# A change to a kernel

A Trainium2 kernel in raw Bass. Each change is traced through the code before it is run; then its result is given, and at the end why.

## The inputs

The reference program's inputs, by name, type and shape:

~~~text
x: float32 [8, 256, 256]
ctx_2048: float32 [8, 1601, 256]
mask_BxS2_bk0: bool [8, 1601]
L0_xattn_wq: float32 [256, 2048]
L0_xattn_wk: float32 [256, 512]
L0_xattn_wv: float32 [256, 512]
L0_xattn_wo: float32 [2048, 256]
L0_xattn_wk_ctx: float32 [256, 512]
L0_xattn_wv_ctx: float32 [256, 512]
L0_xattn_q_norm_w: float32 [128]
L0_xattn_k_norm_w: float32 [128]
L0_ffn_gate: float32 [8, 256]
L0_ffn_expert_bias: float32 [8]
L0_ffn_w1: float32 [8, 128, 256]
L0_ffn_w2: float32 [8, 256, 128]
L0_ffn_w3: float32 [8, 128, 256]
L0_ffn_shared_w1: float32 [128, 256]
L0_ffn_shared_w2: float32 [256, 128]
L0_ffn_shared_w3: float32 [128, 256]
L1_ffn_router_w: float32 [256, 8]
L1_ffn_gate_w: float32 [8, 256, 512]
L1_ffn_up_w: float32 [8, 256, 512]
L1_ffn_down_w: float32 [8, 512, 256]
~~~

## The kernel

This version passes the check below. Parts that the changes do not touch are left out, as marked.

~~~python
from contextlib import ExitStack
import concourse.bass as bass
from concourse import mybir
F32 = mybir.dt.float32
F32R = mybir.dt.float32r
BF16 = mybir.dt.bfloat16
U32 = mybir.dt.uint32
U8 = mybir.dt.uint8
ALU = mybir.AluOpType
ACT = mybir.ActivationFunctionType
AX = mybir.AxisListType
P = 128
B, L, D = 8, 256, 256
T = 1601
NH, NKV, HD = 16, 4, 128
GRP = NH // NKV
DC = D // P
TOK = B * L
NT = TOK // P
# ... lines 20 to 28 left out
E0, H0 = 8, 128
# ... lines 30 to 35 stand in the diff
        return ctx.enter_context(nc.sbuf_tensor(name, shape, dt))
    def psum(name, shape, dt=F32):
        return ctx.enter_context(nc.psum_tensor(name, shape, dt))
    def sem(name):
        sems.append(ctx.enter_context(nc.semaphore(name)))
        return sems[-1]
# ... lines 42 to 57 left out
NORM_TILES = 4
NORM_PARTS = NT // NORM_TILES
def norm_memory(sb, sem, name):
    return (sb(name + "_stats", [P, NT, 6]), sb(name + "_var_eps", [P, NT]),
            sem(name + "_stats_ready"), sem(name + "_var_ready"), sem(name + "_eps_added"), sem(name + "_rstd_ready"))
def norm_mean_var(nc, dve, x_sb, mean_var, memory, part):
    stats, _, stats_ready, var_ready, _, _ = memory
    tiles = range(part * NORM_TILES, (part + 1) * NORM_TILES)
    for t in tiles:
        nc.vector.bn_stats(stats[:, t, :], x_sb[:, t, :]).then_inc(stats_ready, 1)
    for t in tiles:
        dve.wait_ge(stats_ready, t + 1)
        nc.vector.bn_aggr(mean_var[:, t, :], stats[:, t, :]).then_inc(var_ready, 1)
def norm_rstd(nc, pool, mean_var, rstd, half, memory, part):
    _, var_eps, _, var_ready, eps_added, rstd_ready = memory
    tiles = slice(part * NORM_TILES, (part + 1) * NORM_TILES)
    pool.wait_ge(var_ready, (part + 1) * NORM_TILES)
    nc.gpsimd.tensor_scalar(var_eps[:, tiles], mean_var[:, tiles, 1], LN_EPS, 1.0, ALU.add, ALU.mult).then_inc(eps_added, 1)
    pool.wait_ge(eps_added, part + 1)
    nc.gpsimd.tensor_tensor(rstd[:, tiles], var_eps[:, tiles], half[:, 0:NORM_TILES], ALU.pow).then_inc(rstd_ready, 1)
GRAN = 1 + NKV
W1 = (2 * NKV + NH) * HD
LN_EPS, RMS_EPS = 1e-5, 1e-6
# ... lines 81 to 85 left out
    sb, _, sem = scope(ctx, nc)
# ... lines 87 to 90 left out
def self_projections(nc, x_sb, x_dram, const_loads, consts_loaded, w_dram, rope_dram, qw_dram, kw_dram, q_dram, k_dram, v_dram,
                     ctx_t_dram, ctx_w_dram, ctx_operands, mean_var, rstd, half, half_made, ident, ident_dram, sq_sum):
    wq_d, wk_d, wv_d = w_dram
    w2_hi, w2_lo, c_raw, c_hi, c_lo, c_loaded, c_hi_done, c_lo_done, w2_lo_done, _ = ctx_operands
    with ExitStack() as ctx:
        sb, psum, sem = scope(ctx, nc)
        stats = sb("stats1", [P, NT, 6])
        var_eps = sb("var_eps1", [P, NT])
# ... lines 99 to 105 left out
        xn = sb("xn1", [P, 2, D])
# ... lines 107 to 112 left out
        RB = 4
# ... lines 114 to 120 left out
        ps_t = psum("ps_t1", [P, 512])
# ... lines 122 to 125 left out
        WPIECES = W1 // 512
        x_loaded = [sem(f"x_loaded{n}") for n in range(X_PARTS)]
        w_loaded = [sem(f"w1_loaded{j}") for j in range(WPIECES)]
        ident_loaded, tab_loaded, w2_loaded = sem("ident_loaded"), sem("tab_loaded"), sem("w2_loaded")
        stats_ready, var_ready, eps_added, rstd_ready = sem("stats1s"), sem("var1s"), sem("eps1s"), sem("rstd1s")
        w_hi_done, w_lo_done, w2_hi_done = sem("w1_hi_done"), [sem(f"w1_lo_done{j}") for j in range(WPIECES)], sem("w2_hi_done")
        table_ready = sem("table_ready")
        xn_ready, xt_ready = sem("xn1_ready"), sem("xt1_ready")
# ... lines 134 to 261 left out
                def measure(t):
                    if t % X_TILES == 0:
                        dve.wait_ge(x_loaded[t // X_TILES], 16)
                    nc.vector.bn_stats(stats[:, t, :], x_sb[:, t, :]).then_inc(stats_ready, 1)
                    dve.wait_ge(stats_ready, t + 1)
                    nc.vector.bn_aggr(mean_var[:, t, :], stats[:, t, :]).then_inc(var_ready, 1)
# ... lines 268 to 290 left out
                def turn(g):
                    t, j, f = rotated(g)
                    tt = t % QT
                    which = 0 if j == 0 else 1
                    if j == 0:
                        dve.wait_ge(rms_done, t + 1)
                        if t >= 1:
                            dve.wait_ge(turned, 3 * (g - GRAN + 1))
                        nc.vector.tensor_tensor(normed[:, :].rearrange("p (h d) -> p h d", h=NKV),
                                                ps_p[:, 0, :].rearrange("p (h d) -> p h d", h=NKV),
                                                k_rms[:, t, :].unsqueeze(2).to_broadcast([P, NKV, HD]), ALU.mult).then_inc(normed_done, 1)
                        dve.wait_ge(normed_done, t + 1)
                        made = normed[:, :]
                    else:
                        dve.wait_ge(square_done, 3 * (f + 1))
                        made = ps_p[:, j, :]
                    if g >= RB:
                        dve.wait_ge(roped_done, g - RB + 1)
                    src = made.rearrange("p (h s d) -> p h s d", h=GRP, s=2)
                    dst = by_sin[:, g % RB, :].rearrange("p (h s d) -> p h s d", h=GRP, s=2)
                    for s in range(2):
                        sines = table[:, which, 1, tt, s * (HD // 2):(s + 1) * (HD // 2)]
                        nc.vector.tensor_tensor(dst[:, :, s, :], src[:, :, 1 - s, :],
                                                sines.unsqueeze(1).to_broadcast([P, GRP, HD // 2]), ALU.mult).then_inc(turned, 1)
                    nc.vector.tensor_tensor(by_cos[:, g % RB, :].rearrange("p (h d) -> p h d", h=GRP), made.rearrange("p (h d) -> p h d", h=GRP),
                                            table[:, which, 0, tt, :].unsqueeze(1).to_broadcast([P, GRP, HD]), ALU.mult).then_inc(turned, 1)
# ... lines 317 to 462 left out
    _, _, _, kq_loaded, v_loaded, wo_hi, wo_lo, first, (kq_hi, kq_lo, vv_hi, vv_lo) = operands[:9]
    w_hi, w_lo, c_raw, c_hi, c_lo, c_loaded, c_hi_done, c_lo_done, w_lo_done, _ = ctx_operands
# ... lines 465 to 468 left out
        sb, psum, sem = scope(ctx, nc)
# ... lines 470 to 482 left out
        ps_t = psum("ps_t2", [P, 2, 512])
# ... lines 484 to 755 left out
PC = 512
# ... lines 757 to 767 left out
    sb, _, sem = scope(ctx, nc)
# ... lines 769 to 788 left out
    raw_q, raw_k, _, kq_loaded = operands[:4]
# ... lines 790 to 794 left out
    _, _, raw_v, _, v_loaded = operands[:5]
    sp.dma_start(raw_v[:, :], v_dram[bass.ds(it, 1)].rearrange("a p k n -> p (a k n)")).then_inc(v_loaded, 16)
def attention(nc, q_dram, k_dram, v_dram, r_dram, x_sb, ident, ident_bf, mask_bf, ctx_operands, operands):
    _, _, _, kq_loaded, v_loaded, wo_hi, wo_lo, first, (kq_hi, kq_lo, vv_hi, vv_lo), _, q_scaled = operands
    with ExitStack() as ctx:
        sb, psum, sem = scope(ctx, nc)
        second = [sb(f"{name}_{part}1", shape, F32R) for name, shape in OPERANDS for part in ("hi", "lo")]
        q_hi, q_lo, k_hi, k_lo, v_hi, v_lo = zip(first, second)
        w2_hi, w2_lo, _, c_hi, c_lo = ctx_operands[:5]
# ... lines 804 to 811 left out
        ps_s = psum("ps_s", [P, 4, PC])
        ps_t = psum("ps_t", [P, 2, PC])
        ps_o = psum("ps_o", [P, 2, PC])
        scores_ready = sem("scores_ready")
        max_ready = sem("max_ready")
# ... lines 817 to 1162 left out
def moe_two_of_eight(nc, x_sb, norm_next, gate_dram, bias_dram, w1_dram, w3_dram, w2_dram, sw1_dram, sw3_dram, sw2_dram,
                     mean_var, rstd, half, ident, ident_bf, iota):
    with ExitStack() as ctx:
        sb, psum, sem = scope(ctx, nc)
        N = GT * P
        norm = norm_memory(sb, sem, "norm2")
# ... lines 1169 to 1173 left out
        xn = sb("xn4", [P, NT, D])
        xt = sb("xt4", [P, DC, TOK])
        score = sb("score4", [P, NT, E0])
        biased = sb("biased4", [P, NT, E0])
        best = sb("best4", [P, NT, 8])
        best_at = sb("best_at4", [P, NT, 8], U32)
# ... lines 1180 to 1198 left out
        score_exp = sb("score_exp4", [P, NT, E0])
        score_den = sb("score_den4", [P, NT, E0])
# ... lines 1201 to 1208 left out
        w_loaded = [sem(f"w4_loaded{e}") for e in range(E0)]
        sw_loaded, gate_loaded = sem("sw4_loaded"), sem("gate4_loaded")
        w_cast = sem("w4_cast")
        xn_ready, xt_ready, xt_copied = sem("xn4s"), sem("xt4s"), sem("xt4_copied")
        logits, score_exps, score_dens, scored, added = sem("logits4"), sem("score_exp4s"), sem("score_den4s"), sem("scored4"), sem("biased4s")
        maxed, indexed, idx_f = sem("best4s"), sem("best4_at"), sem("chosen4_at")
# ... lines 1215 to 1221 left out
        shared_done, summed, x_added = sem("shared4"), sem("summed4"), sem("x4_added")
        PAIRS = NT // 2
        with nc.Block() as block:
# ... lines 1225 to 1319 left out
                def choose():
                    dve.wait_ge(score_exps, 1)
                    nc.vector.tensor_scalar(score_den[:, :, :], score_exp[:, :, :], 1.0, None, ALU.add).then_inc(score_dens, 1)
                    dve.wait_ge(score_dens, 1)
                    nc.vector.reciprocal(score[:, :, :], score_den[:, :, :]).then_inc(scored, 1)
                    dve.wait_ge(scored, 1)
                    nc.vector.tensor_tensor(biased[:, :, :], score[:, :, :], bias[:, :].unsqueeze(1).to_broadcast([P, NT, E0]), ALU.add).then_inc(added, 1)
                    dve.wait_ge(added, 1)
                    for t in range(NT):
                        nc.vector.max(best[:, t, :], biased[:, t, :]).then_inc(maxed, 1)
                    dve.wait_ge(maxed, NT)
                    for t in range(NT):
                        nc.vector.max_index(best_at[:, t, :], best[:, t, :], biased[:, t, :]).then_inc(indexed, 1)
                    dve.wait_ge(indexed, NT)
                    nc.vector.tensor_copy(chosen_at[:, :, :], best_at[:, :, 0:2]).then_inc(idx_f, 1)
                    dve.wait_ge(idx_f, 1)
                    places = iota[:, 0:E0].unsqueeze(1).to_broadcast([P, NT, E0])
                    for n, (out, s) in enumerate(((first, is_first), (second, is_second))):
                        nc.vector.tensor_tensor(out[:, :, :], places, chosen_at[:, :, n:n + 1].to_broadcast([P, NT, E0]), ALU.is_equal).then_inc(s, 1)
                    dve.wait_ge(is_first, 1)
                    dve.wait_ge(is_second, 1)
                    nc.vector.tensor_tensor(chosen[:, :, :], first[:, :, :], second[:, :, :], ALU.add).then_inc(chosen_s, 1)
                    dve.wait_ge(chosen_s, 1)
                    nc.vector.tensor_tensor(weight[:, :, :], chosen[:, :, :], score[:, :, :], ALU.mult).then_inc(weighted, 1)
# ... lines 1344 to 1421 left out
            def _(pe):
                def turn(g):
                    pe.wait_ge(xn_ready, 2 * g + 2)
                    if g >= 4:
                        pe.wait_ge(xt_copied, g - 3)
                    for t in range(2):
                        for c in range(DC):
                            at = (t * DC + c) * P
                            last = nc.tensor.transpose(turned[g % 4][:, at:at + P], xn[:, 2 * g + t, c * P:c * P + P], ident[:, :])
                    last.then_inc(xt_ready, 1)
# ... lines 1432 to 1515 left out
                for k in range(STEPS0):
# ... lines 1517 to 1523 left out
# ... lines 1524 to 1530 stand in the diff
    KP = CT * P
    SL = 4
    RINGC = 4
    PIECES = [(0, 3), (3, 6), (6, 9), (9, CT)]
    with ExitStack() as ctx:
        sb, psum, sem = scope(ctx, nc)
# ... lines 1537 to 1545 left out
        xn = sb("xn5", [P, 2, D])
# ... lines 1547 to 1553 left out
        piece_sum = sb("piece_sum5", [P, 2, SL])
# ... lines 1555 to 1563 stand in the diff
        tl_first, xn_pool = sem("t5_lo_first"), sem("xn5_pool")
        mask_begun, store_begun = sem("mask5_begun"), sem("store5_begun")
        zeroed, pen_ready, scaled = sem("zeroed5"), sem("pen5s"), sem("rstd5s")
        xn_ready, xt_ready, xt_hi_done, xt_lo_done = sem("xn5s"), sem("xt5s"), sem("xt5_his"), sem("xt5_los")
# ... lines 1568 to 1573 stand in the diff
            if b < 2:
# ... lines 1575 to 1583 left out
        with nc.Block() as block:
            @block.sync
            def _(sp):
                def load_mask(b, j):
                    sp.dma_start(mask[:, j, :], mask_dram[bass.ds(b, 1), :].to_broadcast([P, T])).then_inc(m_loaded[j], 16)
                def load_t(b, x):
                    lo, hi = PIECES[x]
                    sp.dma_start(raw_t[:, lo:hi, :], ctx_t_dram[bass.ds(b * CT + lo, hi - lo)].rearrange("t p c n -> p t (c n)")).then_inc(t_loaded[x], 16)
                def load_r(b, x):
                    lo, hi = PIECES[x]
                    sp.dma_start(raw_r[:, lo:hi, :], ctx_dram[bass.ds(b, 1), lo * P:hi * P, :].rearrange("a (t p) d -> p (a t) d", p=P)).then_inc(r_loaded[x], 16)
                for x in range(4):
# ... lines 1596 to 1601 stand in the diff
                    sp.wait_ge(th_done, x + 1)
# ... lines 1603 to 1623 left out
            def _(pool):
# ... lines 1625 to 1633 left out
                def split_r(i, b, x):
# ... lines 1635 to 1638 left out
                    nc.gpsimd.tensor_tensor(r_lo[:, b % 2, lo:hi, :], raw_r[:, lo:hi, :], r_hi[:, b % 2, lo:hi, :].bitcast(F32),
                                            ALU.subtract).then_inc(rl_done, 1)
                def normalise(i, v):
                    tile = i * UB + v
# ... lines 1643 to 1648 stand in the diff
                def body(i, last):
                    for u in range(UB):
                        if exists(u + 4, last):
                            normalise(i, u + 4)
                        for x in (2 * (u % 2), 2 * (u % 2) + 1):
                            if not last:
# ... lines 1655 to 1660 stand in the diff
                body(LAST, True)
            @block.scalar
            def _(act):
# ... lines 1664 to 1669 left out
                def split_r(i, b, x):
# ... lines 1671 to 1674 left out
                    nc.scalar.activation(r_hi[:, b % 2, lo:hi, :], raw_r[:, lo:hi, :], ACT.Copy).then_inc(rh_done, 1)
                def exp(i, n, p):
                    lo, hi = cols(p)
                    if p == 0:
                        act.wait_ge(neg_max_ready, i * UB + n + 1)
                        if positive(i * UB + n - 1):
# ... lines 1681 to 1690 stand in the diff
                def high_x(i, v):
                    act.wait_ge(xt_ready, i * UB + v + 1)
                    if positive((i * UB + v - 1) * SL):
                        act.wait_ge(scores_ready, (i * UB + v - 1) * SL)
                    nc.scalar.activation(xt_hi[:, v % 2, :, :], ps_o[:, v % 2, D:2 * D].rearrange("p (c n) -> p c n", c=DC), ACT.Copy).then_inc(xt_hi_done, 1)
# ... lines 1696 to 1716 left out
                def body(i, last):
                    for u in range(UB):
                        for s in range(SL):
# ... lines 1720 to 1726 left out
                            if s % 2 == 1 and not (last and u >= 2):
# ... lines 1728 to 1733 stand in the diff
                                store_rows(i - 1, u + 2)
                body(0, False)
# ... lines 1736 to 1741 stand in the diff
            def _(dve):
                def normalise(i, v):
                    tile = bass.ds(i * UB + v, 1)
                    if positive(i * UB + v - 1):
                        dve.wait_ge(xt_ready, i * UB + v - 1)
                    nc.vector.tensor_scalar(xn[:, v % 2, :], x_sb[:, tile, :].rearrange("p a n -> p (a n)"),
# ... lines 1748 to 1781 left out
                def low(i, u, c):
# ... lines 1783 to 1787 left out
                    nc.vector.tensor_tensor(pt_lo[:, k % RINGC, 0:w], ps_t[:, k % 2, 0:w], pt_hi[:, k % RINGC, 0:w].bitcast(F32),
                                            ALU.subtract).then_inc(lo_done, 1)
                def add_x(i, u):
                    tile = bass.ds(i * UB + u, 1)
                    dve.wait_ge(inv_ready, i * UB + u + 1)
# ... lines 1793 to 1798 stand in the diff
                    nc.vector.tensor_scalar(rstd_scaled[:, tiles], rstd[:, tiles], float(D) ** -0.5, None, ALU.mult).then_inc(scaled, 1)
# ... lines 1800 to 1833 left out
                def body(i, last):
                    for u in range(UB):
                        for s in range(SL):
# ... lines 1837 to 1842 left out
                            if s == 1:
                                if positive(i * UB + u):
# ... lines 1845 to 1850 stand in the diff
                            negative_maximum(i, u + 2)
# ... lines 1852 to 1854 left out
                for i in range(1, LAST):
# ... lines 1856 to 1861 stand in the diff
                    if i * UB + v < 4:
                        pe.wait_ge(xn_ready, v + 1)
# ... lines 1864 to 1890 left out
                def transposes(i, u, c):
                    k = u * SL + c
# ... lines 1893 to 1898 stand in the diff
                def products(i, u, c):
# ... lines 1900 to 1909 left out
                    out = ps_o[:, u % 2, 0:D]
                    for n, blk in enumerate(blocks(c)):
                        p_hi, p_lo = pt_hi[:, k % RINGC, n * P:n * P + P], pt_lo[:, k % RINGC, n * P:n * P + P]
                        nc.tensor.matmul(out, p_hi, r_hi[:, b, blk, :], start=blk == 0, stop=False)
# ... lines 1914 to 1919 stand in the diff
# ... lines 1920 to 1925 left out
                def body(i, last):
                    for u in range(UB):
                        for s in range(SL):
# ... lines 1929 to 1934 stand in the diff
# ... lines 1935 to 1938 left out
# ... lines 1939 to 1955 stand in the diff
        upto = sb("upto6", [P, E1, E1])
        share = sb("share6", [P, E1])
        share_int = sb("share6_int", [P, E1])
        slots = sb("slots6", [P, E1])
        slots_upto = sb("slots_upto6", [P, E1, E1])
# ... lines 1961 to 1977 left out
# ... lines 1978 to 1989 stand in the diff
# ... lines 1990 to 1994 left out
# ... lines 1995 to 2029 stand in the diff
                                        best_f[:, :].unsqueeze(2).to_broadcast([P, NT, E1]), ALU.is_equal).then_inc(is_own, 1)
# ... lines 2031 to 2033 left out
                nc.vector.tensor_scalar(share[:, :], ps_n[:, NT * E1:], 1.0 / P, (P - 1) / (2 * P), ALU.mult, ALU.add).then_inc(shared, 1)
# ... lines 2035 to 2087 left out
                nc.vector.tensor_tensor(holds[:, :], beyond[:, :], fact[:, 0, :], ALU.add).then_inc(holds_ready, 1)
                dve.wait_ge(holds_ready, 1)
                nc.vector.tensor_scalar(write_at[:, :], holds[:, :], 1.0, None, ALU.subtract).then_inc(at_ready, 1)
                dve.wait_ge(table_ready, 1)
# ... lines 2092 to 2116 stand in the diff
                    last = nc.tensor.matmul(ps_n[:, (t + 1) * E1:].rearrange("p (n e) -> p n e", e=E1), ones_bf[:, :],
                                            onehot_bf[:, t:t + 1, :].to_broadcast([P, NT - t, E1]), start=False, stop=t == NT - 1, skip_group_check=True)
                last.then_inc(counted, 1)
                pe.wait_ge(facts_ready, 1)
                for t in range(NT):
                    if t % NORM_TILES == 0:
                        pe.wait_ge(in_lanes, t // NORM_TILES + 1)
                    last = nc.tensor.matmul(ps_f[:, :], in_lane[:, t, :], facts[:, t, :, :].rearrange("p n s -> p (n s)"), start=t == 0, stop=t == NT - 1)
# ... lines 2125 to 2142 stand in the diff
    LEAD = RING
    with ExitStack() as ctx:
        sb, psum, sem = scope(ctx, nc)
        xg = sb("xg7", [P, RING, D])
        xn = sb("xn7", [P, 2, D])
        xt = sb("xt7", [P, 2, DC, P])
# ... lines 2149 to 2160 left out
        xn_ready, xt_ready, xt_copied, gate_done, up_done = sem("xn7s"), sem("xt7s"), sem("xt7_copied"), sem("gate7"), sem("up7")
        sig_ready, silu_ready, hid_ready, ht_ready, ht_copied = sem("sig7s"), sem("silu7s"), sem("hid7s"), sem("ht7s"), sem("ht7_copied")
        y_done, made_ready = sem("y7s"), sem("made7s")
        with nc.Block() as block:
# ... lines 2165 to 2181 left out
            def _(pe):
                def turn_x(s):
# ... lines 2184 to 2188 left out
                    last.then_inc(xt_ready, 1)
                def expert(s):
                    return pe.value_load(expert_of[0:1, s:s + 1], min_val=0, max_val=E1 - 1)
                def hidden(s, e):
                    pe.wait_ge(xt_copied, s + 1)
# ... lines 2194 to 2199 stand in the diff
                        last.then_inc(done, 1)
                def turn_h(s):
# ... lines 2202 to 2204 left out
                    for c in range(HC1):
                        last = nc.tensor.transpose(ps_h[:, c * P:c * P + P], hid[:, c * P:c * P + P], ident[:, :])
                    last.then_inc(ht_ready, 1)
                def output(s, e):
# ... lines 2209 to 2221 stand in the diff
                for s in range(ESLOTS):
# ... lines 2223 to 2284 left out
def program(nc, x_dram, ctx_dram, ctx_t_dram, mask_dram, wq, wk, wv, wo, wk_ctx, wv_ctx, q_norm_w, k_norm_w,
            gate, expert_bias, w1, w3, w2, sw1, sw3, sw2, router_w, gate_w, up_w, down_w,
            ident_dram, iota_dram, upper_dram, causal_dram, rope_dram, out_dram):
    q_dram = nc.dram_tensor("q_scratch", (BG, P, GRP, L), F32).ap()
    k_dram = nc.dram_tensor("k_scratch", (BG, P, NK), F32).ap()
    v_dram = nc.dram_tensor("v_scratch", (BG, P, KB, HD), F32).ap()
    r_dram = nc.dram_tensor("r_scratch", (BG * GRP, L), F32).ap()
    x_rows = nc.dram_tensor("x_rows_scratch", (TOK, D), F32).ap()
    with ExitStack() as ctx:
        sb, _, sem = scope(ctx, nc)
        x_sb = sb("x_sb", [P, NT, D])
        ident = sb("ident", [P, P])
        ident_bf = sb("ident_bf", [P, P], BF16)
        iota = sb("iota", [P, P])
        upper_bf = sb("upper_bf", [P, P], BF16)
        ones_bf = sb("ones_bf", [P, P], BF16)
        causal_bf = sb("causal_bf", [P, PC], BF16)
        half = sb("half", [P, 64])
        mean_var = sb("mean_var", [P, NT, 2])
        rstd = sb("rstd", [P, NT])
# ... lines 2305 to 2308 left out
        with ExitStack() as context_ctx:
# ... lines 2310 to 2313 left out
            with ExitStack() as attention_ctx:
                operands = attention_operands(attention_ctx, nc)
                context_projections(nc, ctx_t_dram, k_norm_w, wo, q_dram, k_dram, v_dram, r_dram, half, ident,
                                    ((ident_bf, ident), (upper_bf, upper), (causal_bf, causal)), (consts_loaded, 48), ones_bf,
                                    sq_sum, ctx_operands, operands)
                attention(nc, q_dram, k_dram, v_dram, r_dram, x_sb, ident, ident_bf, causal_bf, ctx_operands, operands)
# ... lines 2320 to 2326 stand in the diff
        read_at = sb("read_at", [P, ESLOTS], U32)
# ... lines 2328 to 2338 stand in the diff
    import numpy as np
    import concourse.bacc as bacc
    from concourse.bass_utils import run_bass_kernel_spmd
    context = np.zeros((B, TP, D), np.float32)
# ... lines 2343 to 2356 left out
        ("ident", np.eye(P, dtype=np.float32)), ("iota", np.tile(np.arange(P, dtype=np.float32), (P, 1))),
# ... lines 2358 to 2368 left out
~~~

## The check

Each version is built for the chip and then run in the instruction-level simulator with its race detector on. The run must end, and the outputs must be finite and agree with the reference within bounds. A version can fail by a data race, a semaphore race, a deadlock, NaN or inf, wrong values, a read of memory that it has not written, or a refusal by the build. The simulator fills memory that was never written with NaN and refuses most reads of bytes that still belong to an earlier tile.

## Change 1, to the kernel above

~~~diff
--- before.py
+++ after.py
@@ -30,6 +30,7 @@
 E1, H1 = 8, 512
 HC1 = H1 // P
 ESLOTS = NT + E1 - 1
+EARLY_ROUTED = NT - 2
 def scope(ctx, nc):
     sems = []
     def sb(name, shape, dt=F32):
@@ -1524,7 +1525,11 @@
                     if k:
                         sums(k - 1)
                 sums(STEPS0 - 1)
-def memory_attention(nc, x_sb, norm, ctx_t_dram, ctx_dram, mask_dram, x_rows, rows_written, mean_var, rstd, half, ident):
+def route_operands(sb, sem):
+    return (sb("router", [P, DC, E1]), sem("router_loaded"), sb("route_mean_var", [P, NT, 2]), sb("route_rstd", [P, NT]),
+            sb("route_score", [P, NT, E1]), sb("route_best", [P, NT, 8]), sb("route_best_at", [P, NT, 8], U32))
+def memory_attention(nc, x_sb, norm, ctx_t_dram, ctx_dram, mask_dram, x_rows, rows_written, mean_var, rstd, half, ident, router_dram, route):
+    router, router_loaded, next_mean_var, next_rstd, score, best, best_at = route
     UB = 2 * QT
     NB = NT // UB
     LAST = NB - 1
@@ -1555,9 +1560,17 @@
         row_sum = sb("row_sum5", [P, 2])
         inv_row = sb("inv_row5", [P, 2])
         inv_sum = sb("inv_sum5", [P, 2])
+        stats = sb("stats8", [P, EARLY_ROUTED, 6])
+        var_eps = sb("var_eps8", [P, EARLY_ROUTED])
+        next_xn = sb("xn8", [P, 3, D])
+        next_xt = sb("xt8", [P, 2, DC, P])
+        score_exp = sb("score_exp8", [P, EARLY_ROUTED, E1])
+        score_den = sb("score_den8", [P, EARLY_ROUTED, E1])
         ps_s = psum("ps_s5", [P, SL, 512])
         ps_t = psum("ps_t5", [P, 2, 512])
         ps_o = psum("ps_o5", [P, 2, 512])
+        TAIL = NT - 4
+        AT = 384
         EARLY = NORM_PARTS - 1
         t_loaded, r_loaded, m_loaded = [sem(f"t5_loaded{x}") for x in range(4)], [sem(f"r5_loaded{x}") for x in range(4)], [sem(f"m5_loaded{j}") for j in range(2)]
         th_done, tl_done, rh_done, rl_done = sem("t5_hi"), sem("t5_lo"), sem("r5_hi"), sem("r5_lo")
@@ -1568,6 +1581,9 @@
         scores_ready, max_ready, neg_max_ready, exp_done = sem("scores5"), sem("max5"), sem("neg_max5s"), sem("exp5")
         sum_ready, recip_ready, inv_ready = sem("sum5"), sem("recip5"), sem("inv5")
         pt_ready, hi_done, lo_done, pv_done, x_added = sem("pt5"), sem("pt5_his"), sem("pt5_los"), sem("pv5"), sem("x5_added")
+        stats_ready, measured, eps_added, rooted = sem("stats8s"), sem("measured8"), sem("eps8_added"), sem("rstd8s")
+        next_xn_ready, next_xt_ready, next_xt_copied, logits = sem("xn8s"), sem("xt8s"), sem("xt8_copied"), sem("logits8")
+        score_exps, score_dens, scored, maxed, indexed = sem("score_exp8s"), sem("score_den8s"), sem("score8s"), sem("best8s"), sem("best8_at")
         def exists(n, last):
             return not (last and n >= UB)
         def wait_low(engine, b, x):
@@ -1596,6 +1612,7 @@
                     load_t(0, x)
                 for j in range(2):
                     load_mask(j, j)
+                sp.dma_start(router[:, :, :], router_dram.rearrange("(c p) e -> p c e", p=P)).then_inc(router_loaded, 16)
                 for x in range(4):
                     load_r(0, x)
                 for x in range(4):
@@ -1643,6 +1660,17 @@
                     pool.wait_ge(xt_ready, tile - 1)
                     nc.gpsimd.tensor_scalar(xn[:, v % 2, :], x_sb[:, tile, :], mean_var[:, tile, 0:1], rstd_scaled[:, tile:tile + 1],
                                             ALU.subtract, ALU.mult).then_inc(xn_pool, 1)
+                def root_next(t):
+                    pool.wait_ge(measured, t + 1)
+                    nc.gpsimd.tensor_scalar(var_eps[:, t:t + 1], next_mean_var[:, t, 1:2], LN_EPS, 1.0, ALU.add, ALU.mult).then_inc(eps_added, 1)
+                    pool.wait_ge(eps_added, t + 1)
+                    nc.gpsimd.tensor_tensor(next_rstd[:, t:t + 1], var_eps[:, t:t + 1], half[:, 0:1], ALU.pow).then_inc(rooted, 1)
+                def normalise_next(t):
+                    pool.wait_ge(rooted, t + 1)
+                    if t >= 3:
+                        pool.wait_ge(next_xt_ready, 2 * (t - 2))
+                    nc.gpsimd.tensor_scalar(next_xn[:, t % 3, :], x_sb[:, t, :], next_mean_var[:, t, 0:1], next_rstd[:, t:t + 1],
+                                            ALU.subtract, ALU.mult).then_inc(next_xn_ready, 1)
                 for x in range(4):
                     split_r(0, 0, x)
                 pool.wait_ge(scaled, 2)
@@ -1655,6 +1683,9 @@
                                 split_t(i, u // 2 + 2, x)
                             if not (last and u >= 2):
                                 split_r(i, u // 2 + 1, x)
+                            if x % 2 == 0 and 0 <= i * UB + u - 1 < EARLY_ROUTED:
+                                root_next(i * UB + u - 1)
+                                normalise_next(i * UB + u - 1)
                 body(0, False)
                 for i in range(1, LAST):
                     body(i, False)
@@ -1681,10 +1712,30 @@
                             act.wait_ge(sum_ready, i * UB + n - 1)
                     nc.scalar.activation(prob[:, n % 2, lo:hi], prob[:, n % 2, lo:hi], ACT.Exp, bias=neg_max[:, n % 4:n % 4 + 1],
                                          accum_out=piece_sum[:, n % 2, p:p + 1]).then_inc(exp_done, 1)
+                def copy_half(n, c):
+                    t, half_at = n - 3, c - 1
+                    act.wait_ge(next_xt_ready, 2 * t + c)
+                    if t >= 2:
+                        act.wait_ge(logits, t - 1)
+                    nc.scalar.activation(next_xt[:, t % 2, half_at, :], ps_t[:, (n * SL + c) % 2, AT:AT + P], ACT.Copy).then_inc(next_xt_copied, 1)
+                def score_exponential(n):
+                    act.wait_ge(logits, n - 3)
+                    nc.scalar.activation(score_exp[:, n - 4, :], ps_t[:, (n * SL) % 2, AT:AT + E1], ACT.Exp, scale=-1.0).then_inc(score_exps, 1)
+                def copy_tail(t):
+                    act.wait_ge(next_xt_ready, 2 * t + 2)
+                    act.wait_ge(logits, t - 1)
+                    nc.scalar.activation(next_xt[:, t % 2, :, :], ps_s[:, t % 2, 0:D].rearrange("p (c n) -> p c n", c=DC), ACT.Copy).then_inc(next_xt_copied, 2)
+                def score_tail(t):
+                    act.wait_ge(logits, t + 1)
+                    nc.scalar.activation(score_exp[:, t, :], ps_s[:, 2 + t % 2, 0:E1], ACT.Exp, scale=-1.0).then_inc(score_exps, 1)
                 def high(i, u, c):
                     k = u * SL + c
                     w = len(blocks(c)) * P
                     act.wait_ge(pt_ready, i * UB * SL + k + 1)
+                    if c in (1, 2) and 0 <= i * UB + u - 3 < TAIL:
+                        copy_half(i * UB + u, c)
+                    if c == 0 and 0 <= i * UB + u - 4 < TAIL:
+                        score_exponential(i * UB + u)
                     if positive(i * UB * SL + k + 1 - RINGC):
                         act.wait_ge(pv_done, i * UB * SL + k + 1 - RINGC)
                     nc.scalar.activation(pt_hi[:, k % RINGC, 0:w], ps_t[:, k % 2, 0:w], ACT.Copy).then_inc(hi_done, 1)
@@ -1728,6 +1779,10 @@
                                 split_r(i, u // 2 + 1, x)
                             if s == 2 and exists(u + 3, last):
                                 high_x(i, u + 3)
+                            if s == 3 and i * UB + u >= TAIL + 2:
+                                copy_tail(i * UB + u - 2)
+                            if s == 0 and i * UB + u == TAIL + 3:
+                                score_tail(TAIL)
                             if s == 3 and u >= 2:
                                 store_rows(i, u - 2)
                             elif s == 3 and positive(i):
@@ -1736,6 +1791,7 @@
                 for i in range(1, LAST):
                     body(i, False)
                 body(LAST, True)
+                score_tail(TAIL + 1)
                 for u in range(2, UB):
                     store_rows(LAST, u)
             @block.vector
@@ -1793,6 +1849,23 @@
                     dve.wait_ge(pv_done, (i * UB + u + 1) * SL)
                     x_t = x_sb[:, tile, :].rearrange("p a n -> p (a n)")
                     nc.vector.scalar_tensor_tensor(x_t, ps_o[:, u % 2, 0:D], inv_sum[:, u % 2:u % 2 + 1], x_t, ALU.mult, ALU.add).then_inc(x_added, 1)
+                def measure(t):
+                    dve.wait_ge(x_added, t + 1)
+                    nc.vector.bn_stats(stats[:, t, :], x_sb[:, t, :]).then_inc(stats_ready, 1)
+                    dve.wait_ge(stats_ready, t + 1)
+                    nc.vector.bn_aggr(next_mean_var[:, t, :], stats[:, t, :]).then_inc(measured, 1)
+                def choose(g):
+                    two = slice(2 * g, 2 * g + 2)
+                    dve.wait_ge(score_exps, 2 * g + 2)
+                    nc.vector.tensor_scalar(score_den[:, two, :], score_exp[:, two, :], 1.0, None, ALU.add).then_inc(score_dens, 1)
+                    dve.wait_ge(score_dens, g + 1)
+                    nc.vector.reciprocal(score[:, two, :], score_den[:, two, :]).then_inc(scored, 1)
+                    dve.wait_ge(scored, g + 1)
+                    for t in (2 * g, 2 * g + 1):
+                        nc.vector.max(best[:, t, :], score[:, t, :]).then_inc(maxed, 1)
+                    for t in (2 * g, 2 * g + 1):
+                        dve.wait_ge(maxed, t + 1)
+                        nc.vector.max_index(best_at[:, t, :], best[:, t, :], score[:, t, :]).then_inc(indexed, 1)
                 def scale_rstd(first, end):
                     dve.wait_ge(norm[-1], end)
                     tiles = slice(first * NORM_TILES, end * NORM_TILES)
@@ -1845,6 +1918,12 @@
                                     add_x(i, u - 1) if u else add_x(i - 1, UB - 1)
                                 if u % 2 == 0 and not last:
                                     penalty(i, u // 2 + 2)
+                                if 0 <= i * UB + u - 1 < EARLY_ROUTED:
+                                    measure(i * UB + u - 1)
+                            if s == 2 and u % 2 == 0 and i * UB + u >= 6:
+                                choose((i * UB + u - 6) // 2)
+                            if s == 2 and i * UB + u == NT - 1:
+                                choose(TAIL // 2 - 1)
                             if s == 2 and exists(u + 3, last):
                                 low_x(i, u + 3)
                         if exists(u + 2, last):
@@ -1856,6 +1935,8 @@
                     body(i, False)
                 body(LAST, True)
                 add_x(LAST, UB - 1)
+                choose(EARLY_ROUTED // 2 - 1)
+                dve.wait_ge(indexed, EARLY_ROUTED)
             @block.tensor
             def _(pe):
                 def transpose_x(i, v):
@@ -1893,6 +1974,10 @@
                     pe.wait_ge(exp_done, (i * UB + u) * SL + c + 1)
                     if positive(i * UB * SL + k - 1):
                         pe.wait_ge(lo_done, i * UB * SL + k - 1)
+                    if c in (1, 2) and 0 <= i * UB + u - 3 < TAIL:
+                        turn_half(i * UB + u - 3, c - 1, ps_t[:, k % 2, AT:AT + P]).then_inc(next_xt_ready, 1)
+                    if c == 0 and 0 <= i * UB + u - 4 < TAIL:
+                        route_next(i * UB + u - 4, ps_t[:, k % 2, AT:AT + E1]).then_inc(logits, 1)
                     for n, blk in enumerate(blocks(c)):
                         last = nc.tensor.transpose(ps_t[:, k % 2, n * P:n * P + P], prob[:, u % 2, blk * P:blk * P + P], ident[:, :])
                     last.then_inc(pt_ready, 1)
@@ -1914,6 +1999,21 @@
                         nc.tensor.matmul(out, p_hi, r_lo[:, b, blk, :], start=False, stop=False)
                         last = nc.tensor.matmul(out, p_lo, r_hi[:, b, blk, :], start=False, stop=blk == CT - 1)
                     last.then_inc(pv_done, 1)
+                def turn_half(t, c, out):
+                    pe.wait_ge(next_xn_ready, t + 1)
+                    return nc.tensor.transpose(out, next_xn[:, t % 3, c * P:c * P + P], ident[:, :])
+                def route_next(t, out):
+                    if t == 0:
+                        pe.wait_ge(router_loaded, 16)
+                    pe.wait_ge(next_xt_copied, 2 * t + 2)
+                    for c in range(DC):
+                        last = nc.tensor.matmul(out, next_xt[:, t % 2, c, :], router[:, c, :], start=c == 0, stop=c == DC - 1)
+                    return last
+                def turn_tail(t):
+                    pe.wait_ge(max_ready, NT * SL)
+                    for c in range(DC):
+                        last = turn_half(t, c, ps_s[:, t % 2, c * P:c * P + P])
+                    last.then_inc(next_xt_ready, 2)
                 for v in range(2):
                     transpose_x(0, v)
                 for p in range(SL):
@@ -1929,6 +2029,10 @@
                             if exists(u + (s + 2) // SL, last):
                                 transposes(i, u + (s + 2) // SL, (s + 2) % SL)
                             products(i, u, s)
+                            if s == 2 and i * UB + u >= TAIL + 2:
+                                turn_tail(i * UB + u - 2)
+                            if s == 3 and i * UB + u >= TAIL + 2:
+                                route_next(i * UB + u - 2, ps_s[:, 2 + u % 2, 0:E1]).then_inc(logits, 1)
                             if s == 2 and exists(u + 3, last):
                                 transpose_x(i, u + 3)
                             if exists(u + 2, last):
@@ -1939,17 +2043,19 @@
                 body(LAST, True)
 TO_INT = 1.5 * 2.0 ** 23
 FACTS = 4
-def route_to_slots(nc, x_sb, router_dram, weights_dram, weights, w_loaded, mean_var, rstd, half, ident, upper_bf, ones_bf, iota,
+def route_to_slots(nc, x_sb, route, weights_dram, weights, w_loaded, half, ident, upper_bf, ones_bf, iota,
                    read_at, write_at, fact, expert_of):
+    router, _, mean_var, rstd, score, best, best_at = route
+    LATE = NT - EARLY_ROUTED
+    late = slice(EARLY_ROUTED, NT)
     with ExitStack() as ctx:
         sb, psum, sem = scope(ctx, nc)
-        norm = norm_memory(sb, sem, "norm4")
-        router = sb("router6", [P, DC, E1])
-        xn = sb("xn6", [P, NT, D])
-        xt = sb("xt6", [P, 2, 2 * DC * P])
-        score = sb("score6", [P, NT, E1])
-        best = sb("best6", [P, NT, 8])
-        best_at = sb("best_at6", [P, NT, 8], U32)
+        stats = sb("stats6", [P, LATE, 6])
+        var_eps = sb("var_eps6", [P, LATE])
+        xn = sb("xn6", [P, LATE, D])
+        xt = sb("xt6", [P, LATE * DC * P])
+        score_exp = sb("score_exp6", [P, LATE, E1])
+        score_den = sb("score_den6", [P, LATE, E1])
         best_f = sb("best_f6", [P, NT])
         onehot = sb("onehot6", [P, NT, E1])
         onehot_bf = sb("onehot6_bf", [P, NT, E1], BF16)
@@ -1978,12 +2084,14 @@
         passed = sb("passed6", [P, ESLOTS, E1])
         passed_n = sb("passed_n6", [P, ESLOTS])
         passed_min = sb("passed_min6", [P, ESLOTS])
-        ps_t = psum("ps_t6", [P, 2, 512])
-        ps_l = psum("ps_l6", [P, NT * E1])
+        ps_t = psum("ps_t6", [P, LATE * DC * P])
+        ps_l = psum("ps_l6", [P, LATE * E1])
         ps_n = psum("ps_n6", [P, (NT + 1) * E1])
         ps_f = psum("ps_f6", [P, FACTS * ESLOTS])
-        router_loaded, upto_ready, tokens_made = sem("router6_loaded"), sem("upto6s"), sem("tokens6_made")
+        upto_ready, tokens_made = sem("upto6s"), sem("tokens6_made")
+        stats_ready, var_ready, eps_added, rooted = sem("stats6s"), sem("var6s"), sem("eps6_added"), sem("rstd6s")
         xn_ready, xt_ready, xt_copied, logits, scored = sem("xn6s"), sem("xt6s"), sem("xt6_copied"), sem("logits6"), sem("scored6")
+        score_exps, score_dens = sem("score_exp6s"), sem("score_den6s")
         choice_begun, maxed, indexed, idx_f = sem("choice6_begun"), sem("best6s"), sem("best6_at"), sem("best6_f")
         own_set, is_own, is_own_bf, counted = sem("own6s"), sem("onehot6s"), sem("onehot6_bfs"), sem("counted6")
         shared, share_rounded, slots_ready, upto_slots, ends = sem("share6s"), sem("share6_ints"), sem("slots6s"), sem("slots_upto6s"), sem("end6s")
@@ -1995,35 +2103,37 @@
         with nc.Block() as block:
             @block.sync
             def _(sp):
-                sp.dma_start(router[:, :, :], router_dram.rearrange("(c p) e -> p c e", p=P)).then_inc(router_loaded, 16)
-                for dst, src in zip(weights, weights_dram):
-                    sp.dma_start(dst[:, :, :, :], src.rearrange("e (c p) n -> p e c n", p=P)).then_inc(w_loaded, 16)
+                for dst, src, loaded in zip(weights, weights_dram, w_loaded):
+                    sp.dma_start(dst[:, :, :, :], src.rearrange("e (c p) n -> p e c n", p=P)).then_inc(loaded, 16)
             @block.vector
             def _(dve):
                 by_row = iota[:, 0:E1].unsqueeze(2).to_broadcast([P, E1, E1])
                 by_col = iota[:, 0:E1].unsqueeze(1).to_broadcast([P, E1, E1])
+                for t in range(LATE):
+                    nc.vector.bn_stats(stats[:, t, :], x_sb[:, EARLY_ROUTED + t, :]).then_inc(stats_ready, 1)
+                for t in range(LATE):
+                    dve.wait_ge(stats_ready, t + 1)
+                    nc.vector.bn_aggr(mean_var[:, EARLY_ROUTED + t, :], stats[:, t, :]).then_inc(var_ready, 1)
                 nc.vector.tensor_tensor(upto[:, :, :], by_col, by_row, ALU.is_le).then_inc(upto_ready, 1)
-                norm_mean_var(nc, dve, x_sb, mean_var, norm, 0)
-                for t in range(NT):
-                    if t % NORM_TILES == 0:
-                        part = t // NORM_TILES
-                        if part + 1 < NORM_PARTS:
-                            norm_mean_var(nc, dve, x_sb, mean_var, norm, part + 1)
-                        dve.wait_ge(norm[-1], part + 1)
-                    nc.vector.tensor_scalar(xn[:, t, :], x_sb[:, t, :], mean_var[:, t, 0:1], rstd[:, t:t + 1], ALU.subtract, ALU.mult).then_inc(xn_ready, 1)
+                dve.wait_ge(rooted, 1)
+                for t in range(LATE):
+                    tile = EARLY_ROUTED + t
+                    nc.vector.tensor_scalar(xn[:, t, :], x_sb[:, tile, :], mean_var[:, tile, 0:1], rstd[:, tile:tile + 1], ALU.subtract, ALU.mult).then_inc(xn_ready, 1)
                 dve.wait_ge(tokens_made, 1)
                 for n, src in enumerate((token[:, :], mean_var[:, :, 0], rstd[:, :])):
                     nc.vector.tensor_copy(own[:, :, n], src).then_inc(own_set, 1)
+                dve.wait_ge(score_exps, 1)
+                nc.vector.tensor_scalar(score_den[:, :, :], score_exp[:, :, :], 1.0, None, ALU.add).then_inc(score_dens, 1)
+                dve.wait_ge(score_dens, 1)
+                nc.vector.reciprocal(score[:, late, :], score_den[:, :, :]).then_inc(scored, 1)
                 dve.wait_ge(scored, 1)
-                dve.sem_inc(choice_begun, 1)
-                for t in range(NT):
+                for t in range(EARLY_ROUTED, NT):
                     nc.vector.max(best[:, t, :], score[:, t, :]).then_inc(maxed, 1)
-                dve.wait_ge(maxed, NT)
-                dve.sem_inc(choice_begun, 1)
-                for t in range(NT):
+                dve.wait_ge(maxed, LATE)
+                for t in range(EARLY_ROUTED, NT):
                     nc.vector.max_index(best_at[:, t, :], best[:, t, :], score[:, t, :]).then_inc(indexed, 1)
                 nc.vector.tensor_copy(own[:, :, 3], best[:, :, 0]).then_inc(own_set, 1)
-                dve.wait_ge(indexed, NT)
+                dve.wait_ge(indexed, LATE)
                 nc.vector.tensor_copy(best_f[:, :], best_at[:, :, 0]).then_inc(idx_f, 1)
                 dve.wait_ge(idx_f, 1)
                 nc.vector.tensor_tensor(onehot[:, :, :], iota[:, 0:E1].unsqueeze(1).to_broadcast([P, NT, E1]),
@@ -2092,25 +2202,17 @@
                 dve.wait_ge(at_ready, 2)
             @block.tensor
             def _(pe):
-                pe.wait_ge(router_loaded, 16)
-                def turn(g):
-                    pe.wait_ge(xn_ready, 2 * g + 2)
-                    if g >= 2:
-                        pe.wait_ge(xt_copied, g - 1)
-                    for t in range(2):
-                        for c in range(DC):
-                            last = nc.tensor.transpose(ps_t[:, g % 2, (t * DC + c) * P:(t * DC + c + 1) * P], xn[:, 2 * g + t, c * P:c * P + P], ident[:, :])
-                    last.then_inc(xt_ready, 1)
-                turn(0)
-                for g in range(NT // 2):
-                    if g + 1 < NT // 2:
-                        turn(g + 1)
-                    pe.wait_ge(xt_copied, g + 1)
-                    for t in range(2):
-                        for c in range(DC):
-                            last = nc.tensor.matmul(ps_l[:, (2 * g + t) * E1:(2 * g + t + 1) * E1], xt[:, g % 2, (t * DC + c) * P:(t * DC + c + 1) * P],
-                                                    router[:, c, :], start=c == 0, stop=c == DC - 1)
-                    last.then_inc(logits, 1)
+                pe.wait_ge(xn_ready, LATE)
+                for t in range(LATE):
+                    for c in range(DC):
+                        last = nc.tensor.transpose(ps_t[:, (t * DC + c) * P:(t * DC + c + 1) * P], xn[:, t, c * P:c * P + P], ident[:, :])
+                last.then_inc(xt_ready, 1)
+                pe.wait_ge(xt_copied, 1)
+                for t in range(LATE):
+                    for c in range(DC):
+                        last = nc.tensor.matmul(ps_l[:, t * E1:(t + 1) * E1], xt[:, (t * DC + c) * P:(t * DC + c + 1) * P],
+                                                router[:, c, :], start=c == 0, stop=c == DC - 1)
+                last.then_inc(logits, 1)
                 pe.wait_ge(is_own_bf, 1)
                 nc.tensor.matmul(ps_n[:, 0:NT * E1], upper_bf[:, :], onehot_bf[:, :, :].rearrange("p t e -> p (t e)"), start=True, stop=False, skip_group_check=True)
                 for t in range(NT):
@@ -2125,18 +2227,17 @@
                 last.then_inc(held, 1)
             @block.scalar
             def _(act):
-                for g in range(NT // 2):
-                    act.wait_ge(xt_ready, g + 1)
-                    if g >= 2:
-                        act.wait_ge(logits, g - 1)
-                    nc.scalar.activation(xt[:, g % 2, :], ps_t[:, g % 2, :], ACT.Copy).then_inc(xt_copied, 1)
-                act.wait_ge(logits, NT // 2)
-                nc.scalar.activation(score[:, :, :], ps_l[:, :].rearrange("p (t e) -> p t e", t=NT), ACT.Sigmoid).then_inc(scored, 1)
+                act.wait_ge(xt_ready, 1)
+                nc.scalar.activation(xt[:, :], ps_t[:, :], ACT.Copy).then_inc(xt_copied, 1)
+                act.wait_ge(logits, 1)
+                nc.scalar.activation(score_exp[:, :, :], ps_l[:, :].rearrange("p (t e) -> p t e", t=LATE), ACT.Exp, scale=-1.0).then_inc(score_exps, 1)
             @block.gpsimd
             def _(pool):
                 nc.gpsimd.iota(token[:, :], [[P, NT]], base=1, channel_multiplier=1, allow_small_or_imprecise_dtypes=True).then_inc(tokens_made, 1)
-                for part in range(NORM_PARTS):
-                    norm_rstd(nc, pool, mean_var, rstd, half, norm, part)
+                pool.wait_ge(var_ready, LATE)
+                nc.gpsimd.tensor_scalar(var_eps[:, :], mean_var[:, late, 1], LN_EPS, 1.0, ALU.add, ALU.mult).then_inc(eps_added, 1)
+                pool.wait_ge(eps_added, 1)
+                nc.gpsimd.tensor_tensor(rstd[:, late], var_eps[:, :], half[:, 0:LATE], ALU.pow).then_inc(rooted, 1)
 def moe_slots(nc, x_rows, rows_written, weights, out_rows, ident, read_at, write_at, fact, expert_of, w_loaded):
     gate_w, up_w, down_w = weights
     RING = 6
@@ -2194,6 +2295,8 @@
                     if s >= 1:
                         pe.wait_ge(hid_ready, s)
                     for ps, w, done in ((ps_g, gate_w, gate_done), (ps_u, up_w, up_done)):
+                        if s == 0:
+                            pe.wait_ge(w_loaded[0 if w is gate_w else 1], 16)
                         for c in range(DC):
                             last = nc.tensor.matmul(ps[:, :], xt[:, s % 2, c, :], w[:, bass.ds(e, 1), c, :].rearrange("p a n -> p (a n)"),
                                                     start=c == 0, stop=c == DC - 1)
@@ -2209,13 +2312,14 @@
                     pe.wait_ge(ht_copied, s + 1)
                     if s >= 2:
                         pe.wait_ge(made_ready, s - 1)
+                    if s == 0:
+                        pe.wait_ge(w_loaded[2], 16)
                     for c in range(HC1):
                         last = nc.tensor.matmul(ps_y[:, s % 2, 0:D], ht[:, c, :], down_w[:, bass.ds(e, 1), c, :].rearrange("p a n -> p (a n)"),
                                                 start=c == 0, stop=c == HC1 - 1)
                     last.then_inc(y_done, 1)
                 turn_x(0)
                 turn_x(1)
-                pe.wait_ge(w_loaded[0], w_loaded[1])
                 hidden(0, expert(0))
                 turn_h(0)
                 hidden(1, expert(1))
@@ -2320,7 +2424,8 @@
         norm_next = norm_memory(sb, sem, "norm3")
         moe_two_of_eight(nc, x_sb, norm_next, gate, expert_bias, w1, w3, w2, sw1, sw3, sw2, mean_var, rstd, half, ident, ident_bf, iota)
         rows_written = sem("rows_written")
-        memory_attention(nc, x_sb, norm_next, ctx_t_dram, ctx_dram, mask_dram, x_rows, rows_written, mean_var, rstd, half, ident)
+        route = route_operands(sb, sem)
+        memory_attention(nc, x_sb, norm_next, ctx_t_dram, ctx_dram, mask_dram, x_rows, rows_written, mean_var, rstd, half, ident, router_w, route)
         gate_sb = sb("gate_w", [P, E1, DC, H1])
         up_sb = sb("up_w", [P, E1, DC, H1])
         down_sb = sb("down_w", [P, E1, HC1, D])
@@ -2328,11 +2433,11 @@
         write_at = sb("write_at", [P, ESLOTS], U32)
         fact = sb("fact", [P, FACTS, ESLOTS])
         expert_of = sb("expert_of", [P, ESLOTS], U32)
-        w_loaded = sem("w6_loaded")
-        route_to_slots(nc, x_sb, router_w, (gate_w, up_w, down_w), (gate_sb, up_sb, down_sb), w_loaded, mean_var, rstd, half, ident, upper_bf, ones_bf, iota,
+        w_loaded = [sem(f"w6_loaded{n}") for n in range(3)]
+        route_to_slots(nc, x_sb, route, (gate_w, up_w, down_w), (gate_sb, up_sb, down_sb), w_loaded, half, ident, upper_bf, ones_bf, iota,
                        read_at, write_at, fact, expert_of)
         moe_slots(nc, x_rows, (rows_written, 16 * NT), (gate_sb, up_sb, down_sb), out_dram.rearrange("b l d -> (b l) d"),
-                  ident, read_at, write_at, fact, expert_of, (w_loaded, 3 * 16))
+                  ident, read_at, write_at, fact, expert_of, w_loaded)
 def kernel(x, ctx_2048, mask_BxS2_bk0, L0_xattn_wq, L0_xattn_wk, L0_xattn_wv, L0_xattn_wo, L0_xattn_wk_ctx, L0_xattn_wv_ctx,
            L0_xattn_q_norm_w, L0_xattn_k_norm_w, L0_ffn_gate, L0_ffn_expert_bias, L0_ffn_w1, L0_ffn_w2, L0_ffn_w3,
            L0_ffn_shared_w1, L0_ffn_shared_w2, L0_ffn_shared_w3, L1_ffn_router_w, L1_ffn_gate_w, L1_ffn_up_w, L1_ffn_down_w):
~~~

### Trace

1. Inventory, in diff order.
- `EARLY_ROUTED = NT - 2` = 14.
- `route_operands`: long-lived router, `route_*` buffers and `router_loaded`.
- `memory_attention`: new SBUF buffers, `TAIL` = 12, `AT` = 384, 13 semaphores, and a router DMA.
- Pool: `root_next`, `normalise_next`. ACT: `copy_half`, `score_exponential`, `copy_tail`, `score_tail`.
- DVE: `measure`, `choose`. PE: `turn_half`, `route_next`, `turn_tail`.
- These use spare columns of `ps_t5`, and `ps_s5` at the end.
- `route_to_slots`: routes only tiles 14 and 15, uses Exp instead of Sigmoid, drops the router load and the `choice_begun` increments.
- `moe_slots`: three weight semaphores, waited at s == 0. The driver passes `route` and the list.

2. Constants. L = 256 gives two tiles per batch, so UB = 4, NB = 4, LAST = 3. CT for 1601 rows is 13. `PIECES` is 3, 3, 3, 4 blocks. Does column 384 collide with the probability transposes? With three blocks, chunks 0, 1, 2 use columns 0..383, and the extra goes to 384..511. Chunk 3 has four blocks and hosts no extra. `blocks` itself is left out; `PIECES` agrees with this split.

3. Pool and DVE, first trip. At n = 1, s = 1, DVE does `add_x` of tile 0, then `measure(0)` waits `x_added` 1 and its own `stats_ready` 1. Pool at n = 1 waits `measured` 1, then `eps_added` 1, then `rooted` 1, and writes `next_xn` slot 0. Middle: t = 3 reuses slot 0 and waits `next_xt_ready` 2, both halves of tile 0. Last: t = 13 at n = 14 waits 22, tiles 0..10, and slot 1 last held tile 10. Correct.

4. PE halves. `turn_half(t, ...)` runs at n = t+3, c = 1 and 2, with n from 3 to 14. It is issued two chunks ahead, at PE trips (t+2, s=3) and (t+3, s=0). It needs Pool trip t+1, which needs DVE trip (t+1, s=1), which needs `pv_done` 4(t+1) from PE trip (t, s=3). All of that comes before in PE order, so no cycle appears. Pool's second piece of each trip now sits behind `root_next`, yet serves a later batch's tiles.

5. Is the extra region read before being overwritten? For chunk K, ACT's `high` waits `pt_ready` K+1, then runs `copy_half`, then the high copy. DVE `low` reads the high copy's result. PE chunk K+2 first does `pe.wait_ge(lo_done, i * UB * SL + k - 1)`, which covers chunk K. ScalarE is strict FIFO by the Trainium skill's PSUM page, so the earlier copy precedes the high copy. This orders c = 1 before the four-block chunk 3 in bank 1, and c = 0 before c = 2 in bank 0.

6. The same wait addresses bank conflict. Different engines touching one bank and quadrant together collide, even at disjoint columns, as the skill's PSUM page warns. PE writes the bank only after DVE's read of K; ACT's extra read comes after `pt_ready`, when PE has left the bank. DVE's `low` comes after the high copy.

7. `route_next(t)` is at n = t+4, c = 0, issued at PE (n-1, s=2), and waits `next_xt_copied` 2t+2. The second copy is in `high` of chunk (n-1, 2), which is K-2. PE already waited on that chunk's low, so the new wait adds no cycle. Its `start` clears bits of bank 0, but that bank holds completed transposes, and the two router matmuls are adjacent. `next_xt` reuse: tile t waits `logits` t-1, which covers tile t-2.

8. Tail. At (14, 2), `transposes(15, 0)` carries `route_next(11)`, making `logits` 12. Then `turn_tail(12)` waits `max_ready` 64 and writes `ps_s` bank 0, making `next_xt_ready` 24+2 = 26. ACT at (14, 3) waits 26 and `logits` 11, copies, giving 26 copied. PE at (14, 3) waits 26, writes bank 2, making `logits` 13. Could ACT be stuck before its copy? PE has already issued `transposes(15, 1)` and products by then, so a high copy up to two chunks ahead is served. The exact lead is left out.

9. Tile 13: bank 1, count 28, copied 28, `logits` 14 in bank 3 (2 + u%2, u = 3). `score_tail(12)` reads bank 2 with `logits` 13; `score_tail(13)` reads bank 3 with 14, after the ACT body. Do late scores still use `ps_s`? Tile 15's scores are made two tiles ahead, and `max_ready` 64 covers DVE's reads; `exp` reads `prob`.

10. `choose`: g = 0..4 at n = 6, 8, 10, 12, 14; g = 5 at n = 15; g = 6 after the body. g = 0 needs 2 exponentials, present from n = 5. g = 5 needs 12, the last from high(15, 0). g = 6 needs 14. Increments occur in tile order provided high(15, 0) precedes `score_tail(12)` at (15, 0); the latter stands late in the trip. `maxed` is cumulative, t+1.

11. `route_to_slots`: DVE's `var_ready` 2, Pool's `eps_added` 1, `rooted` 1, then normalise. `own_set` still totals four. Tiles 0..13 of `best`, `best_at`, mean and rstd were written in the earlier block; the last `choose` call is followed by `dve.wait_ge(indexed, EARLY_ROUTED)`. Logits start at column 0 and 8 of one bank, one group after another, so bit clearing harms nothing.

12. Who waits `choice_begun`? Sync, tensor, scalar and gpsimd bodies are printed and have none; part of DVE is left out. A waiter there would be DVE waiting on its own marker, which nothing printed suggests.

13. The router DMA is awaited with 16 at t == 0 on PE, before its first read; later use is in a following block. Gate waits `w_loaded[0]`, up waits `[1]`, down waits `[2]`, each before its first matmul at s = 0. The removed joint wait is covered.

14. Space. PSUM in memory attention stays at 4+2+2 = 8 banks. SBUF grows there by 336+56+3072+2048+448+448 = 6408 bytes, plus 1792 for `route`. The phase holds large context operands whose declarations are left out, so the total cannot be formed. This remains a moderate unknown. Operands are legal: Pool touches no PSUM, ACT reads fp32 PSUM, and DVE max works on eight values.

15. Weighing: no printed line gives a fault. The riskiest access is PE's extra output at `AT` in a bank shared with ACT and DVE readers, closed by the `lo_done` wait ahead of it. Residual risks are SBUF space and left-out lead distances. The forecast is a pass.

Verdict before the run: it passes the check (chance of passing: 82 in 100).

### Result

The version passed the check. It also gave the right result on a Trainium2 chip.

## Why change 1 passed

A near version failed with a data race:

~~~text
RaceCondition: Single-core race (core 0)
WRITE(score_exp8) without proper synchronization with prior op READ(score_exp8) which is DVE instruction #4625, but this WRITE is only synchronized with DVE instructions through #4616.
Prior Instruction I-48191 : DVE TensorScalarPtr wait:S[score_exp8s]>=7 out=[dt.float32@score_den8_set+96:[[112, 128], [1, 16]]] in=[dt.float32@score_exp8_set+96:[[112, 128], [1, 16]], 1] op0=AluOpType.add reverse0=False op1=AluOpType.bypass reverse1=False apply_transpose=False is_tensor_scalar_addr=False is_scalar_tensor_tensor=False is_tensor_tensor_scan=False negate_second_output=False  update:S[score_den8s]++1
[cut]
~~~

From that version to this one:

~~~diff
--- before.py
+++ after.py
@@ -1857,5 +1857,5 @@
                 def choose(g):
                     two = slice(2 * g, 2 * g + 2)
-                    dve.wait_ge(score_exps, g + 1)
+                    dve.wait_ge(score_exps, 2 * g + 2)
                     nc.vector.tensor_scalar(score_den[:, two, :], score_exp[:, two, :], 1.0, None, ALU.add).then_inc(score_dens, 1)
                     dve.wait_ge(score_dens, g + 1)
~~~

The easy place to break is `choose`, which reads exponentials two tiles at a time while ScalarE makes them one tile at a time. `score_exponential` and `score_tail` each end in `.then_inc(score_exps, 1)`, so pair g, tiles 2g and 2g+1, needs a count of 2g+2. The line `dve.wait_ge(score_exps, 2 * g + 2)` asks for it: 2 for g = 0, 12 for g = 5, 14 for g = 6. All 14 increments are made, 12 by `score_exponential` and 2 by `score_tail`.

The near version waited for `g + 1`. Its message shows a VectorE read of `score_exp8_set+96`, 16 values wide, which is tiles 12 and 13 (12 × 8 = 96), so g = 6, under `wait:S[score_exp8s]>=7`. Seven increments cover only tiles 0..6, so that wait does not order the ScalarE writes of tiles 12 and 13 against that read. The checker words it as a write not synchronised with a prior read. The wrong threshold also allows the read to come first and take unwritten values.

The rule comes from the code, one increment per tile. The engines synchronise only through semaphores, as the Trainium skill's architecture page states. This version also gave the right result on the chip.

The trace in hindsight. Step 10 decided it: it set each `choose` against its exponentials, 2 for g = 0, 12 for g = 5 and 14 for g = 6, the count the near version lacks. Step 15 ranked the `AT` columns as the riskiest access, while the near version broke at the wait of step 10. Steps 8, 10, 12 and 14 leaned on left-out lines: the lead between PE and ScalarE, the place of `high(15, 0)` before `score_tail(TAIL)`, a possible waiter on `choice_begun`, and the SBUF total. The pass settles, for the simulator and the build, that no deadlock, race or lack of space follows from them; the chip run shows a right result there.

To carry over. When a consumer takes a group of tiles per step and the producer increments once per tile, check that the wait counts tiles through the end of the group, not groups, for the first and the last group.
